# A change to a kernel

A Trainium2 kernel in Tile. Each change is traced through the code before it is run; then its result is given, and at the end why.

## The inputs

From the reference program:

~~~python
kernel_name = 'mk_gnn_preln_d1_gnn_r8_98e71b'
_drawn_inputs = setup_inputs
def setup_inputs(seed: int=0):
    np.random.seed(seed)
    _w = jnp.asarray
    def _rec_inputs():
        import jax
        import jax.numpy as jnp
        _gk = jax.random.key(seed)
        x = -0.0005121 + 1.001 * jax.random.normal(jax.random.fold_in(_gk, 1), (12500, 64), jnp.float32)
        _s = jax.random.randint(jax.random.fold_in(_gk, 2), (100000,), 0, 12500, jnp.int32)
        _d = jax.random.randint(jax.random.fold_in(_gk, 3), (100000,), 0, 12500, jnp.int32)
        _loop = jnp.arange(12500, dtype=jnp.int32)
        src = jnp.concatenate([_s, _d, _loop])
        dst = jnp.concatenate([_d, _s, _loop])
        _o = jnp.argsort(dst, stable=True)
        src = src[_o]
        dst = dst[_o]
        edge_weight1 = jax.random.uniform(jax.random.fold_in(_gk, 12), (212500, 1), jnp.float32, 0.0, 0.999999)
        return (x, src, dst, edge_weight1)
    x, src, dst, edge_weight1 = _rec_inputs()
    def _L0_gnn_setup():
        import jax, jax.numpy as jnp
        import numpy as np
        N_NODES = 6250
        N_EDGES = 100000
        NODE_NF = 64
        HIDDEN_NF = 128
        def _linear_params(key, fan_in, fan_out):
            kw, kb = jax.random.split(key)
            bound = 1.0 / np.sqrt(fan_in)
            W = jax.random.uniform(kw, (fan_in, fan_out), minval=-bound, maxval=bound, dtype=jnp.float32)
            b = jax.random.uniform(kb, (fan_out,), minval=-bound, maxval=bound, dtype=jnp.float32)
            return (W, b)
        key = jax.random.key(seed)
        ks = jax.random.split(key, 8)
        h = jax.random.normal(ks[0], (N_NODES, NODE_NF), dtype=jnp.float32)
        row = jax.random.randint(ks[1], (N_EDGES,), 0, N_NODES)
        col = jax.random.randint(ks[2], (N_EDGES,), 0, N_NODES)
        dist = jax.random.uniform(ks[3], (N_EDGES, 1), dtype=jnp.float32)
        eW1, eb1 = _linear_params(ks[4], 2 * NODE_NF + 1, HIDDEN_NF)
        eW2, eb2 = _linear_params(ks[5], HIDDEN_NF, HIDDEN_NF)
        nW1, nb1 = _linear_params(ks[6], HIDDEN_NF + NODE_NF, HIDDEN_NF)
        nW2, nb2 = _linear_params(ks[7], HIDDEN_NF, NODE_NF)
        return {'h': h, 'row': row, 'col': col, 'dist': dist, 'eW1': eW1, 'eb1': eb1, 'eW2': eW2, 'eb2': eb2, 'nW1': nW1, 'nb1': nb1, 'nW2': nW2, 'nb2': nb2}
    _L0_gnn_all = _L0_gnn_setup()
    _L0_gnn_in = {k: v for k, v in _L0_gnn_all.items() if k in ('eW1', 'eb1', 'eW2', 'eb2', 'nW1', 'nb1', 'nW2', 'nb2')}
    del _L0_gnn_all
    return {'x': x, 'src': src, 'dst': dst, 'edge_weight1': edge_weight1, 'L0_gnn_eW1': _L0_gnn_in['eW1'], 'L0_gnn_eb1': _L0_gnn_in['eb1'], 'L0_gnn_eW2': _L0_gnn_in['eW2'], 'L0_gnn_eb2': _L0_gnn_in['eb2'], 'L0_gnn_nW1': _L0_gnn_in['nW1'], 'L0_gnn_nb1': _L0_gnn_in['nb1'], 'L0_gnn_nW2': _L0_gnn_in['nW2'], 'L0_gnn_nb2': _L0_gnn_in['nb2']}
def setup_inputs(seed=0):
    import zlib
    import numpy as np
    out = dict(_drawn_inputs(seed))
    spreads = {}
    factors = {'edge_weight1': 43.543, 'L0_gnn_eb1': 2.706, 'L0_gnn_nb1': 4.602}
    for name, (base, spread) in spreads.items():
        noise = np.random.default_rng([zlib.crc32(name.encode()), seed]).standard_normal(out[name].shape)
        drawn = base * np.exp(spread * noise) if base else spread * noise
        out[name] = jnp.asarray(drawn.astype(out[name].dtype))
    for name, factor in factors.items():
        out[name] = (out[name] * factor).astype(out[name].dtype)
    return out
~~~

## The kernel

This version passes the check below. Parts that the changes do not touch are left out, as marked.

~~~python
import itertools
from contextlib import ExitStack
import concourse.bass as bass
import concourse.tile as tile
from concourse import mybir
from concourse._compat import with_exitstack
from concourse.masks import make_identity
F32 = mybir.dt.float32
F16 = mybir.dt.float16
BF16 = mybir.dt.bfloat16
I32 = mybir.dt.int32
AF = mybir.ActivationFunctionType
OP = mybir.AluOpType
AX = mybir.AxisListType
PSUM = bass.MemoryType.PSUM
DRAM = bass.MemoryType.DRAM
P = 128
L = 125
WL = 58
STEP = 25
SPAN = 3 * STEP + WL
FEW = 12
HB = 64
BLK = 1024
HALF = BLK // 2
TB = BLK // P
PAIR = 2 * BLK
G = 4
W = 144
EPS = 1e-5
LEVELS = [(1, 18, 0), (1, 32, 0), (2, 58, 32), (2, 79, 96), (2, 101, 96), (2, 123, 96), (2, 145, 96), (2, 165, 128)]
LEVELS += [(1, 184, 0), (1, 194, 32), (1, 202, 96), (1, 208, 128)]
ENDS = [P * sum(n for n, _, _ in LEVELS[: w + 1]) for w in range(len(LEVELS))]
SURE = [end - spare for end, (_, _, spare) in zip(ENDS, LEVELS)]
ROWS = ENDS[-1]
CAP = ROWS // P
FIRST = 4
ZP, ZB = 96, 5
FILL0, FILL_EACH, FILL_LATE = 22, 2, 8
AFTER = mybir.DependencyInfo(mybir.DependencyClass.Sync, mybir.DependencyReason.DATA)
def rows_of(ap, parts):
    return bass.AP(tensor=ap.tensor, offset=ap.offset, ap=[[0, parts], [1, ap.shape[-1]]])
@with_exitstack
def tile_gnn(ctx: ExitStack, tc: tile.TileContext, x, src, dst, ew, eW1, eb1, eW2, eb2, nW1, nb1, nW2, nb2, out):
    nc = tc.nc
    N, D = x.shape
    H = eW2.shape[0]
    E = src.shape[0]
    assert D == 64 and H == P and N % L == 0
    NB = N // L
    assert NB % G == 0 and NB <= P
    NP = -(-E // PAIR)
    LAST = E - (NP - 1) * PAIR
    PAD = PAIR - LAST
    assert LEVELS[-1][1] == -(-E // BLK) and PAD < BLK and PAD % FEW == 0 and (-PAD) % HALF >= FEW
    const = ctx.enter_context(tc.tile_pool(name="const", bufs=1))
    dram = ctx.enter_context(tc.tile_pool(name="dram", bufs=1, space=DRAM))
    q = dram.tile([(NB * CAP + 1) * P, W], F32, name="q")
    zeros = const.tile([ZP, P * G * W // ZP], F32, name="zeros")
# ... lines 60 to 63 left out
        for w, (_, _, spare) in enumerate(LEVELS)
        for r in range(SURE[w], ENDS[w], P)
        for B in range(0, NB // G, ZB)
# ... lines 67 to 69 left out
    def fill(w, B, r):
        part = quads[B : B + ZB, r * G * W : min(r + P, ENDS[w]) * G * W].rearrange("b (r n) -> r b n", r=ZP)
        i = nc.scalar.dma_start(part, zeros[:, None, : part.shape[-1]].to_broadcast(list(part.shape))).ins
        for group in ("rows", "loads"):
            tc.declare_no_dep(i, group=group, reason="rows of ranks that lie before the empty slots")
        tc.add_to_no_dep_group(f"fills{w}", i)
        filled[w].append(i.name)
    def rows16(dma, to, of):
        for part in (slice(0, 112), slice(112, L)):
            dma(to[part], of[part])
    CH = 12
    NE, EARLY = 16, 30
    x_rows = x.rearrange("(l b) d -> l b d", b=NB)
    ident = const.tile([P, P], F32, name="ident")
    make_identity(nc, ident)
    identb = const.tile([P, P], BF16, name="identb")
    nc.vector.tensor_copy(identb, ident)
    part_i = const.tile([P, 1], I32, name="part_i")
    nc.gpsimd.iota(part_i, pattern=[[0, 1]], base=0, channel_multiplier=1)
    part = const.tile([P, 1], F32, name="part")
    nc.vector.tensor_copy(part, part_i)
    part1 = const.tile([P, 1], F32, name="part1")
    nc.vector.tensor_scalar(part1, part, 1.0, None, op0=OP.add)
    nodes_i = const.tile([P, L], I32, name="nodes_i")
    nc.gpsimd.iota(nodes_i, pattern=[[1, L]], base=1, channel_multiplier=0)
    ahead_i = const.tile([P, P], I32, name="ahead_i")
    nc.gpsimd.iota(ahead_i, pattern=[[1, P]], base=0, channel_multiplier=-1)
    early_i = const.tile([P, TB, TB], I32, name="early_i")
    nc.gpsimd.iota(early_i, pattern=[[1, TB], [-1, TB]], base=0, channel_multiplier=0)
    nodes1 = const.tile([P, L], F32, name="nodes1")
    nc.vector.tensor_copy(nodes1, nodes_i)
    w1 = const.tile([P, 2, H], F32, name="w1")
    w1n = const.tile([P, H], F32, name="w1n")
# ... lines 103 to 106 left out
    eb1b = const.tile([P, H], F32, name="eb1b")
    nc.gpsimd.dma_start(eb1b, rows_of(eb1, P))
    w1d = const.tile([P, H], F32, name="w1d")
    nc.gpsimd.dma_start(w1d, rows_of(eW1[2 * D : 2 * D + 1, :], P))
    w2 = const.tile([P, H], F32, name="w2")
    nc.gpsimd.dma_start(w2, eW2)
    w1g = const.tile([P, H], F32, name="w1g")
    nc.gpsimd.dma_start(w1g, nW1[D:, :])
    w2n = const.tile([P, D], F32, name="w2n")
    nc.gpsimd.dma_start(w2n, nW2)
    nb1c = const.tile([P, 1], F32, name="nb1c")
    nc.gpsimd.dma_start(nb1c, bass.AP(tensor=nb1.tensor, offset=nb1.offset, ap=[[1, P], [1, 1]]))
    b2r = const.tile([1, G, H], F32, name="b2r")
    nc.gpsimd.dma_start(b2r, bass.AP(tensor=eb2.tensor, offset=eb2.offset, ap=[[0, 1], [0, G], [1, H]]))
    eb2r = b2r[:, 0, :]
    nb2b = const.tile([P, D], F32, name="nb2b")
    nc.gpsimd.dma_start(nb2b, rows_of(nb2, P))
    same = const.tile([P, 1], F32, name="same")
    plus = const.tile([P, 1], F32, name="plus")
# ... lines 126 to 129 left out
    ones = const.tile([1, P], F32, name="ones")
    nc.vector.memset(ones, 1.0)
    before = const.tile([P, P], BF16, name="before")
    nc.vector.tensor_scalar(before, ahead_i, 0.0, float(G), op0=OP.is_gt, op1=OP.mult)
    every = const.tile([P, P], BF16, name="every")
    nc.vector.memset(every, float(G))
    early = const.tile([P, TB, TB], F32, name="early")
    nc.vector.tensor_scalar(early, early_i, 0.0, float(G), op0=OP.is_gt, op1=OP.mult)
    bad = const.tile([P, 2], F32, name="bad")
    nc.vector.memset(bad, 0.0)
    ta = dram.tile([P * NB, H], F32, name="ta")
    tb = dram.tile([P * NB, H], F32, name="tb")
    dests = dram.tile([NP, 2, 2, HALF], BF16, name="dests")
    tb0 = dram.tile([P * NE, H], F32, name="tb0")
    ta_buckets, tb_buckets = (t.rearrange("(l b) f -> l b f", b=NB) for t in (ta, tb))
    def product(s, hr, ps, tag, to):
        abs_ = []
        for a in range(2):
            half = slice(a * D, (a + 1) * D)
            ab = ps.tile([P, G // 2, H], F32, name="ab", tag=tag)
            for i in range(G // 2):
                nc.tensor.matmul(ab[:, i], hr[half, i, :], w1[half, s, :], start=True, stop=True)
            abs_.append(ab)
        for a in range(2):
            nc.scalar.copy(to.rearrange("l (i a) h -> l a i h", a=2)[:, a], abs_[a])
    hd = dram.tile([P, NB // 2, P], F32, name="hd")
    bkE = const.tile([P, 2 * TB, NP], F32, name="bkE")
    locE = const.tile([P, 2 * TB, NP], F32, name="locE")
    offE = const.tile([P, 2 * TB, NP], F32, name="offE")
    base_i = const.tile([1, NP], I32, name="base_i")
    NW = 3
    wins = [const.tile([P, 2, 2, H], F32, name=f"win{i}") for i in range(NW)]
    for win in wins:
        nc.vector.memset(win, 0.0)
    def extra_rows(dma):
        for win in wins:
            for i, row in enumerate((eW1[2 * D : 2 * D + 1, :], eb1)):
                of = bass.AP(tensor=row.tensor, offset=row.offset, ap=[[0, 1], [0, 2], [1, H]])
                for a in range(2):
                    at = a * HB + WL + i
                    dma(win[at : at + 1, :, a, :], of)
    out_rows = out.rearrange("(l b) d -> l b d", b=NB)
    def nodes_in(B, sb):
        b = B * G
        xr = sb.tile([L, G, D], F32, name="xr")
        rows16(nc.sync.dma_start, xr, x_rows[:, b : b + G, :])
        nc.gpsimd.tensor_tensor(xr, xr, nb2b[:L, None, :].to_broadcast([L, G, D]), op=OP.add)
        hr = sb.tile([P, G // 2, P], F32, name="hrn")
        nc.sync.dma_start(hr, hd[:, b // 2 : b // 2 + G // 2, :])
        return xr, hr
    def nodes(B, xr, hr, ps, sb, tag):
        b = B * G
        zs = sb.tile([P, 2, G // 2, L], F32, name="zs")
        z = [ps.tile([P, G // 2, L], F32, name="z", tag=tag) for _ in range(2)]
        for a in range(2):
            nc.tensor.matmul(z[a], w1g, aggT[:, b + a : b + G : 2, :], start=True, stop=False)
        for a in range(2):
            half = slice(a * D, (a + 1) * D)
            nc.tensor.matmul(z[a], w1n[half, :], hr[half, :, :L], start=False, stop=True)
        for a in range(2):
            nc.scalar.activation(zs[:, a], z[a], AF.Silu, bias=nb1c)
        yield
        o = ps.tile([L, G, D], F32, name="o", tag=tag)
        for t in range(G):
            nc.tensor.matmul(o[:, t, :], zs[:, t % 2, t // 2, :], w2n, start=True, stop=True)
        yield
        os_ = sb.tile([L, G, D], F32, name="os")
        nc.vector.tensor_tensor(os_, o, xr, op=OP.add)
        yield
        rows16(nc.sync.dma_start, out_rows[:, b : b + G, :], os_)
    NQ = 4
    ld = ctx.enter_context(tc.tile_pool(name="ld", bufs=2))
    wk = ctx.enter_context(tc.tile_pool(name="wk", bufs=2))
    cnt = ctx.enter_context(tc.tile_pool(name="cnt", bufs=1))
    qsp = ctx.enter_context(tc.tile_pool(name="qs", bufs=8))
    top = ctx.enter_context(tc.tile_pool(name="to", bufs=4))
    with ExitStack() as work:
        mm = work.enter_context(tc.tile_pool(name="mm", bufs=4, space=PSUM))
        p2p = work.enter_context(tc.tile_pool(name="p2", bufs=2, space=PSUM))
        sgp = work.enter_context(tc.tile_pool(name="sg", bufs=2, space=PSUM))
        work.enter_context(
            tc.manual_schedule(
                engines={mybir.EngineType.PE, mybir.EngineType.DVE, mybir.EngineType.Activation, mybir.EngineType.SP}
            )
        )
        base = cnt.tile([P, NB], F32, name="base")
        nc.vector.memset(base, -1.0)
        full = cnt.tile([P, NB], F32, name="full")
        mine = cnt.tile([P, TB, NB], F32, name="mine")
        blk, lists = {}, {}
        nblocks = -(-E // BLK)
        needed = [min(w for w, (_, end, _) in enumerate(LEVELS) if s < end) for s in range(nblocks)]
        def load_rows(s):
            if s < nblocks:
                p, g = s // 2, s % 2
                if g == 0:
                    bc = ld.tile([P, 2, HALF], BF16, name="bc")
# ... lines 227 to 234 left out
        def windows(p):
            table, end = (tb, NB * P) if 2 * p >= EARLY else (tb0, NE * P) if p else (tb0[: G * P], G * P)
            assert 2 * p < EARLY or len(done_b) == NB // G
            at = nc.sync.value_load(base_i[:, p : p + 1], min_val=0, max_val=end - SPAN)
            for a in range(2):
                rows = table[bass.ds(at, SPAN), :]
                of = [[H, WL], [2 * STEP * H, 2], [1, H]]
                of = bass.AP(tensor=rows.tensor, offset=rows.offset + a * STEP * H, ap=of)
                nc.sync.dma_start(wins[p % NW][a * HB : a * HB + WL, :, a, :], of)
        def load(s):
            if s < nblocks:
                p, g = s // 2, s % 2
                if g == 0:
                    if p != 1:
                        windows(p)
                    lists[p][1] = ld.tile([P, 2, HALF], F32, name="pick")
                blk[s] += [wins[p % NW][:, g], lists[p][1][:, g]]
            if s:
                load_rows(s + 1)
# ... lines 254 to 268 left out
        def count(s):
            if s < nblocks:
# ... lines 271 to 274 left out
                oh = wk.tile([P, TB, NB], BF16, name="oh")
# ... lines 276 to 281 left out
                each = wk.tile([P, NB], BF16, name="each")
# ... lines 283 to 297 left out
            if limits:
                u = wk.tile([P, NB], F32, name="u")
                v = wk.tile([P, 1], F32, name="v")
# ... lines 301 to 308 left out
            here = mm.tile([P, 2, NB], F32, name="here", tag="mm")
            nc.tensor.matmul(here[:, 0], before, each, start=True, stop=True)
            nc.tensor.matmul(here[:, 1], every, each, start=True, stop=True)
            if g == 0:
# ... lines 313 to 315 left out
                eq = wk.tile(wide, F32, name="eq")
# ... lines 317 to 320 left out
                pre = wk.tile([P, 2 * TB], F32, name="pre")
# ... lines 322 to 327 left out
            rank = wk.tile([P, TB], F32, name="rank")
            nc.vector.tensor_reduce(rank, mine, AX.X, OP.add)
            to = top.tile([P, TB], I32, name="to")
# ... lines 331 to 335 left out
        def send(s):
            p, g = s // 2, s % 2
            assert p in scaled
            _, win, pick, to = blk.pop(s)
            n = min(BLK, E - s * BLK)
            nt = -(-n // P)
            yield
            two = [2 if G + t < nt else 1 for t in range(min(G, nt))]
            qps = [mm.tile([P, 2, 2, H], F32, name="qp", tag="mm") for _ in range(2)]
            for t, k in enumerate(two):
                nc.tensor.matmul(
                    qps[t // 2][:, t % 2, :k], pick[:, t * P : (t + 1) * P], win[:, :k], start=True, stop=True
                )
            parts = []
            for i, qp in enumerate(qps):
                qs = qsp.tile([P, 2, 2, W], F32, name="qs")
                mine = [(t, k) for t, k in enumerate(two) if t // 2 == i]
                same = [(slice(0, 2), 2)] if mine == [(2 * i, 2), (2 * i + 1, 2)] else [
                    (slice(t % 2, t % 2 + 1), k) for t, k in mine
                ]
                for ts, k in same:
                    nc.scalar.copy(qs[:, ts, :k, :H], qp[:, ts, :k, :])
                parts.append((i, same, qs))
            for i, same, qs in parts:
                places = locE[:, g * TB : (g + 1) * TB, p].rearrange("p (a i t) -> p i t a", a=2, i=2)
                for ts, k in same:
                    at = places[:, i, ts, :k]
                    nc.scalar.copy(qs[:, ts, :k, H:], at[:, :, :, None].to_broadcast(list(at.shape) + [W - H]))
                for a in range(2):
                    for t in range(2 * i, 2 * i + 2):
                        j = a * G + t
                        if j >= nt:
                            continue
                        k = min(P, n - j * P)
                        ins = nc.gpsimd.indirect_dma_start(
                            out=q[:],
                            out_offset=bass.IndirectOffsetOnAxis(ap=to[:k, j : j + 1], axis=0),
                            in_=qs[:k, t % 2, a, :],
                            in_offset=None,
                        ).ins
                        tc.declare_no_dep(ins, group="rows", reason="each edge has a row of its own")
                        tc.declare_no_dep(ins, group="loads", reason="loaded ranks were full before")
                        for w in filled:
                            if s < ready_at[w]:
                                tc.declare_no_dep(ins, group=f"fills{w}", reason="ranks before the empty slots")
                            for zeroed in filled[w] if s >= ready_at[w] else []:
                                tc.add_manual_dep(ins, zeroed, AFTER)
                        tc.add_to_no_dep_group("rows", ins)
                        tc.add_to_no_dep_group(f"rows{needed[s]}", ins)
                        last_rows[s] = ins
                yield
        last_rows = {}
        def send_all(s0, s1):
            for s in range(s0, s1):
                load(s + 2)
                i, rest = divmod(s - FILL0, FILL_EACH)
                if rest == 0 and 0 <= i < len(fills):
                    fill(*fills[i])
                for j, _ in enumerate(itertools.zip_longest(send(s), count(s + 1))):
                    pending[needed[s]] -= j == PIECES - 1
                    yield
        batches = [(w, B, n) for w, (n, _, _) in enumerate(LEVELS) for B in range(NB // G)]
        steps = [(w, B, n, g) for w, B, n in batches for g in range(n)]
        PIECES = 1 + TB // G
        pending = [needed.count(w) for w in range(len(LEVELS))]
        batch, st = {}, {}
        most = max(n for _, _, n in batches)
        def fetch(i):
            if i >= len(batches):
                return
            c, B, n = batches[i]
            assert not any(pending[: c + 1])
            while B not in done_a:
                next(feed)
            at = B * G * ROWS + G * (ENDS[c] - n * P)
            qt = ld2.tile([P, G * most, W], F32, name="qt")
            ins = nc.sync.dma_start(
                qt[:, : G * n, :].rearrange("p j w -> p (j w)"),
                q[at : at + G * n * P, :].rearrange("(p j) w -> p (j w)", p=P),
            ).ins
            for later in range(c + 1, len(LEVELS)):
                tc.declare_no_dep(ins, group=f"rows{later}", reason="these ranks were full before")
            tc.add_manual_dep(ins, last_rows[LEVELS[c][1] - 1].name, AFTER)
            tc.add_to_no_dep_group("loads", ins)
            a = ld2.tile([P, G, H], F32, name="a")
            nc.sync.dma_start(a, ta_buckets[:, B * G : B * G + G])
            batch[c, B] = [qt, a, None]
            if c == len(LEVELS) - 1:
                node_in[B] = nodes_in(B, ndp[0])
        def of(k):
            c, B, n, g = steps[k]
            return batch[c, B], [((g * G + t) % n * G + (g * G + t) // n, (g * G + t) // n) for t in range(G)]
        def s_lr(k):
            (qt, _, _), tiles = of(k)
            loc = qt.rearrange("p j w -> p (j w)").bitcast(BF16)
            lr = mm.tile([P, G, P], F32, name="lr", tag="mm")
            for t, (j, _) in enumerate(tiles):
                at = 2 * (j * W + H) + 1
                nc.tensor.matmul(lr[:L, t, :], loc[:, at : at + 1].to_broadcast([P, L]), identb, start=True, stop=True)
            st[k] = {"lr": lr}
        def s_one_t(k):
            oneT = wk.tile([L, G, P], F32, name="oneT")
            nc.vector.tensor_scalar(oneT, st[k].pop("lr")[:L], part1[:L, :], None, op0=OP.is_equal)
            st[k]["oneT"] = oneT
        def s_pt(k):
            (qt, a, _), tiles = of(k)
            oneT = st[k].pop("oneT")
            pt = mm.tile([P, G, P], F32, name="pt", tag="mm")
            for t, (j, _) in enumerate(tiles):
                nc.tensor.matmul(
                    pt[:, t, :], qt[:, j, :H], ident, is_transpose=True, start=t == 0, stop=False, skip_group_check=True
                )
            for b, same in itertools.groupby(range(G), lambda t: tiles[t][1]):
                same = list(same)
                cols = slice(same[0], same[-1] + 1)
                nc.tensor.matmul(
                    pt[:, cols, :], a[:L, b, :], oneT[:, cols, :], start=False, stop=True, skip_group_check=True
                )
            e1 = wk.tile([P, G, P], F32, name="e1")
            nc.scalar.activation(e1, pt, AF.Silu)
            st[k]["e1"] = e1
        def s_one(k):
            (qt, _, _), tiles = of(k)
            c, B, n, g = steps[k]
            wide = [P, G // n, n, L]
            loc = qt[:, : G * n, H : H + 1].rearrange("p (j b) w -> p b j w", b=G)
            one = wk.tile([P, G, L], F32, name="one")
            nc.vector.tensor_tensor(
                one.rearrange("p (b j) l -> p b j l", j=n),
                nodes1[:, None, None, :].to_broadcast(wide),
                loc[:, tiles[0][1] : tiles[0][1] + G // n].to_broadcast(wide),
                op=OP.is_equal,
            )
            st[k]["one"] = one
            if g == n - 1:
                fetch(c * (NB // G) + B + NQ)
        def s_bias(k):
            p2 = p2p.tile([P, G, H], F32, name="p2")
            nc.scalar.copy(p2, b2f)
            st[k]["p2"] = p2
        def s_p2(k):
            e1, p2 = st[k].pop("e1"), st[k].pop("p2")
            for t in range(G):
                nc.tensor.matmul(
                    p2[:, t, :], e1[:, t, :], w2, start=False, stop=t == G - 1, skip_group_check=True
                )
            e2 = wk.tile([P, G, H], F32, name="e2")
            nc.scalar.activation(e2, p2, AF.Silu)
            st[k]["e2"] = e2
        def s_seg(k):
            c, B, n, g = steps[k]
            item, tiles = of(k)
            if g == 0:
                item[2] = sgp.tile([P, G, L], F32, name="seg")
            e2, one = st[k].pop("e2"), st[k].pop("one")
            for t, (j, b) in enumerate(tiles):
                nc.tensor.matmul(item[2][:, b, :], e2[:, t, :], one[:, t, :], start=j < G, stop=j >= G * (n - 1))
        def s_add(k):
            c, B, n, g = steps[k]
            if g < n - 1:
                return
            v = aggT[:, B * G : B * G + G, :]
            seg = batch.pop((c, B))[2]
            if c == 0:
                nc.vector.tensor_copy(v, seg)
            else:
                nc.vector.tensor_tensor(v, v, seg, op=OP.add)
            if c == len(LEVELS) - 1:
                tails.append(nodes(B, *node_in.pop(B), mm, ndp[1], "mm"))
        tails, node_in = [], {}
        turn = [
            (s_pt, 1), (s_add, -2), (s_one_t, 2), None, (s_bias, 1), (s_p2, 0), (s_one, 0), None, (s_seg, -1), None, (s_lr, 3), None,
        ]
        hooks = sum(1 for s in turn if s is None)
        def norm(xs, n):
            xs = xs[:, :n, :]
            wide = [P, n, D]
            mean = fp.tile([P, NE], F32, name="mean")[:, :n]
            nc.vector.tensor_reduce(mean, xs, AX.X, OP.add)
            nc.vector.tensor_scalar(mean, mean, 1.0 / D, None, op0=OP.mult)
            cen = fp1.tile([P, NE, D], F32, name="cen")[:, :n]
# ... lines 517 to 519 left out
            var = fp.tile([P, NE], F32, name="var")[:, :n]
# ... lines 521 to 527 left out
        def turned(xs, g):
            ht = mm.tile([P, G // 2, P], F32, name="ht", tag="mm")
            for i in range(G // 2):
                nc.tensor.transpose(
                    ht[:, i, :], xs[:, g + 2 * i : g + 2 * i + 2, :].rearrange("p j d -> p (j d)"), ident
                )
            hr = fp.tile([P, G // 2, P], F32, name="hr")
            nc.scalar.copy(hr, ht)
            return hr
        def first_rows(g):
            hr = turned(x0, g)
            yield
            got = fp.tile([P, G, H], F32, name="got")
            product(1, hr, mm, "mm", got)
            yield
            nc.scalar.dma_start(tb0.rearrange("(j p) f -> p j f", p=P)[:, g : g + G, :], got)
            yield
        def loaded(b0, n, xs):
            for part_ in (slice(0, 112), slice(112, L)):
                nc.sync.dma_start(xs[part_, :n, :], x_rows[part_, b0 : b0 + n, :])
            yield
        def normed(b0, n, xs):
            yield from norm(xs, n)
            yield
            ready.add(b0)
        def products(b0, g, xs):
# ... lines 554 to 557 left out
            rows_a = fp.tile([P, G, H], F32, name="rows_a")
# ... lines 559 to 563 left out
            got = fp.tile([P, G, H], F32, name="got")
# ... lines 565 to 569 left out
        def turns(todo, width):
            todo, doing = [x if type(x) is tuple else (None, x) for x in todo], []
            while todo or doing:
                if todo and len(doing) < width and (todo[0][0] is None or todo[0][0] in ready):
                    doing.append(todo.pop(0)[1])
                for d in list(doing):
                    if next(d, 0) == 0:
                        doing.remove(d)
                    else:
                        yield
        def destinations():
            lim = lp.tile([NP, 1], F32, name="lim")
            nc.vector.tensor_scalar(lim, part[:NP], EARLY / 2 - 0.5, float((NB - NE) * P), op0=OP.is_gt, op1=OP.mult)
            nc.vector.tensor_scalar(lim, lim, float(NE * P - SPAN), None, op0=OP.add)
            few = lp.tile([NP, 1], F32, name="few")
# ... lines 585 to 600 left out
            lot = mm.tile([1, NP], F32, name="lot", tag="mm")
# ... lines 602 to 604 left out
        def by_edges():
            for k0 in range(0, 2 * TB, 4):
                tr = mm.tile([P, 4, NP], F32, name="tr", tag="mm")
                for k in range(4):
                    nc.tensor.transpose(tr[:, k, :], sf[:, (k0 + k) * P : (k0 + k + 1) * P], ident[:NP, :NP])
                nc.scalar.add(srcE[:, k0 : k0 + 4, :], tr, float(NB + 1))
                yield
        def sources(p0, p1):
# ... lines 613 to 620 left out
            if p1 == NP:
                end = (nblocks - 1) % 2 * TB
                nt, k = divmod(E - (nblocks - 1) * BLK, P)
                over = lp.tile([P, 1], F32, name="over")
# ... lines 625 to 629 left out
        def scale(p0, p1):
            v = bkE[:, :, p0:p1]
            q4 = lp.tile([P, 2 * TB, p1 - p0], F32, name="q4", tag=f"q4{p0}")
            nc.vector.tensor_scalar(q4, v, 0.5 - G / 2 - 1.0, 1.0 / G, op0=OP.add, op1=OP.mult)
            nc.vector.tensor_scalar(q4, q4, float(3 * 2**22), None, op0=OP.add)
            yield
            nc.vector.tensor_scalar(q4, q4, -float(3 * 2**22), None, op0=OP.add)
            nc.vector.scalar_tensor_tensor(offE[:, :, p0:p1], q4, float(ROWS * G - G), v, op0=OP.mult, op1=OP.add)
            scaled.update(range(p0, p1))
        def checks():
            ends = lp.tile([NP, 2, 4], F32, name="ends")
            for i, (op, sign, limit) in enumerate(((OP.max, 1.0, WL - 0.5), (OP.min, -1.0, 0.5))):
                nc.vector.tensor_reduce(ends[:, i, :], fv, AX.X, op)
                nc.vector.tensor_tensor(ends[:, i, :], ends[:, i, :], lo, op=OP.subtract)
                nc.vector.tensor_scalar(ends[:, i, :], ends[:, i, :], sign, limit, op0=OP.mult, op1=OP.is_gt)
                yield
            nc.vector.tensor_reduce(bad[:NP, 0:1], ends.rearrange("p i g -> p (i g)"), AX.X, OP.max)
            yield
        def groups():
            starts = list(range(0, NB, CH))
            size = lambda b0: min(CH, NB - b0)
            of = [(b0, size(b0), xss[i % len(xss)]) for i, b0 in enumerate(starts)]
            todo = [loaded(*of[0]), loaded(*of[1]), normed(*of[0])]
            for i, b0 in enumerate(starts):
                if i + 2 < len(starts):
                    todo.append((b0, loaded(*of[i + 2])))
                todo += [(b0, products(b0, g, of[i][2])) for g in range(0, size(b0), G)]
                if i + 1 < len(starts):
                    todo.insert(len(todo) - size(b0) // G + 1, normed(*of[i + 1]))
            return todo
        done_a, done_b, ready, scaled = [], [], set(), set()
        feeding = ExitStack()
        fp = feeding.enter_context(tc.tile_pool(name="fp", bufs=3, side="right"))
        fp1 = feeding.enter_context(tc.tile_pool(name="fp1", bufs=1, side="right"))
        xss = [fp1.tile([P, CH, D], F32, name=f"xs{i}") for i in range(3)]
        for xs in xss:
            nc.gpsimd.memset(xs, 0.0)
        with tc.tile_pool(name="lists", bufs=1, side="right") as lp:
            x0 = lp.tile([P, NE, D], F32, name="x0")
            x0_rows = x[: NE * P, :].rearrange("(j p) d -> p j d", p=P)
            nc.sync.dma_start(x0[:, :G, :], x0_rows[:, :G, :])
            srcR = lp.tile([NP, PAIR], I32, name="srcR")
            dstR = lp.tile([NP, PAIR], I32, name="dstR")
            f, sf = (lp.tile([NP, PAIR], F32, name=n) for n in ("f", "sf"))
            srcE = lp.tile([P, 2 * TB, NP], F32, name="srcE")
            fv = f.rearrange("p (g e) -> p g e", e=HALF)
            lo = lp.tile([NP, 4], F32, name="lo")
            rowsD = lp.tile([NP, 2, 2, HALF], BF16, name="rowsD")
# ... lines 678 to 721 left out
            for _ in sending:
                for _ in range(4):
                    next(feed, None)
        aggp = ctx.enter_context(tc.tile_pool(name="aggp", bufs=1))
        aggT = aggp.tile([P, NB, L], F32, name="aggT")
        b2f = aggp.tile([P, G, H], F32, name="b2f")
        for _ in range(2):
            p2 = p2p.tile([P, G, H], F32, name="p2")
            nc.tensor.matmul(p2, ones, b2r, start=True, stop=True)
            nc.scalar.copy(b2f, p2)
        ld2 = work.enter_context(tc.tile_pool(name="ld2", bufs=NQ))
        ndp = []
        pieces = send_all(2 * FIRST, nblocks)
        LEAD = 3 * PIECES
        total = PIECES * (nblocks - 2 * FIRST)
        goal_of = lambda w: min(PIECES * (LEVELS[w][1] - 2 * FIRST) + LEAD, total)
        for done in range(1, goal_of(0) + 1):
            next(pieces)
            for _ in range(3):
                next(feed, None)
        for i in range(NQ):
            fetch(i)
        first = -3
        marks = [(0, goal_of(0))]
        for w in range(1, len(LEVELS)):
            start = w * (NB // G) - NQ
            by = sum(x[2] for x in batches[: start + 1]) - 2
            marks.append((hooks * (by - first), goal_of(w)))
        at = 0
        for k in range(first, len(steps) + 2):
            for s in turn:
                if s is None:
                    while len(marks) > 1 and at >= marks[1][0]:
                        marks.pop(0)
                    if len(marks) > 1:
                        (t0, n0), (t1, n1) = marks[:2]
                        goal = n0 + (n1 - n0) * (at + 1 - t0) / (t1 - t0)
                        while done + 1 <= goal + 0.001:
                            next(pieces, None)
                            done += 1
                    at += 1
                    for _ in range(2):
                        if not ndp and next(feed, 0) == 0:
                            feeding.close()
                            for name, bufs in (("nd_in", NQ + 2), ("nd", 2)):
                                ndp.append(work.enter_context(tc.tile_pool(name=name, bufs=bufs, side="right")))
                    if tails and next(tails[0], 0) == 0:
                        tails.pop(0)
                else:
                    f, ahead = s
                    if 0 <= k + ahead < len(steps):
                        f(k + ahead)
        for t in tails:
            for _ in t:
                pass
    flag_i = const.tile([1, 1], I32, name="flag_i")
    with tc.tile_pool(name="fl", bufs=1) as fl, tc.tile_pool(name="flp", bufs=1, space=PSUM) as flp:
        fp = flp.tile([1, P], F32, name="fp")
        s = fl.tile([P, 1], F32, name="s")
        nc.vector.tensor_tensor(s, bad[:, 0:1], bad[:, 1:2], op=OP.add)
        nc.tensor.transpose(fp, s, ident)
        m = fl.tile([1, 1], F32, name="m")
# ... lines 784 to 786 left out
    with tc.If(flag > 0):
        general_sums(tc, N, E, NB, H, src, dst, ew, ta, tb, aggT, w1d, eb1b, w2, ident, ones, eb2r, part)
        with tc.tile_pool(name="fin", bufs=2) as fin, tc.tile_pool(name="fps", bufs=4, space=PSUM) as fps:
# ... lines 790 to 792 left out
def general_sums(tc, N, E, NB, H, src, dst, ew, ta, tb, aggT, w1d, eb1b, w2, ident, ones, eb2r, part):
    nc = tc.nc
    NR = -(-(N + P) // P)
    ET = E // P
    with ExitStack() as ctx:
        gd = ctx.enter_context(tc.tile_pool(name="gd", bufs=1, space=DRAM))
        gc = ctx.enter_context(tc.tile_pool(name="gc", bufs=1))
        gw = ctx.enter_context(tc.tile_pool(name="gw", bufs=1))
        gp = ctx.enter_context(tc.tile_pool(name="gp", bufs=1, space=PSUM))
        sums = gd.tile([NR * P, H], F32, name="sums")
        zero = gc.tile([P, H], F32, name="zero")
# ... lines 804 to 807 left out
        diff = gc.tile([P, P], I32, name="diff")
        nc.gpsimd.iota(diff, pattern=[[1, P]], base=0, channel_multiplier=-1)
        before = gc.tile([P, P], F32, name="before")
        nc.vector.tensor_scalar(before, diff, 0.0, None, op0=OP.is_lt)
        spare = gc.tile([P, 1], F32, name="spare")
        nc.vector.tensor_scalar(spare, part, float(N), None, op0=OP.add)
        def tile_of(at, n):
            col = lambda v: v[bass.ds(at, n)].rearrange("(p o) -> p o", o=1)
            si = gw.tile([P, 1], I32, name="si")
            nc.sync.dma_start(si[:n], col(src))
            di = gw.tile([P, 1], I32, name="di")
            nc.sync.dma_start(di[:n], col(dst))
            w = gw.tile([P, 1], F32, name="w")
            nc.sync.dma_start(w[:n], ew[bass.ds(at, n), :])
            pre = gw.tile([P, H], F32, name="gpre")
            nc.vector.tensor_scalar(pre[:n], w1d[:n], w[:n], None, op0=OP.mult)
            nc.vector.tensor_tensor(pre[:n], pre[:n], eb1b[:n], op=OP.add)
            for k, (idx, table) in enumerate(((si, ta[:]), (di, tb[:]))):
                got = gw.tile([P, H], F32, name=f"got{k}")
# ... lines 827 to 833 left out
            sf = gw.tile([P, 1], F32, name="gsf")
            nc.vector.tensor_copy(sf[:n], si[:n])
            srow = gp.tile([P, P], F32, name="srow")
            nc.tensor.transpose(srow[:n, :n], sf[:n].to_broadcast([n, n]), ident[:n, :n])
            same = gw.tile([P, P], F32, name="same")
            nc.vector.tensor_tensor(same[:n, :n], srow[:n, :n], sf[:n].to_broadcast([n, n]), op=OP.is_equal)
            scr = gw.tile([P, P], F32, name="scr")
            nc.vector.tensor_tensor(scr[:n, :n], same[:n, :n], before[:n, :n], op=OP.mult)
            off = gw.tile([P, 1], F32, name="off")
            nc.vector.tensor_reduce(off[:n], scr[:n, :n], AX.X, OP.max)
            to = gw.tile([P, 1], F32, name="gto")
            nc.vector.tensor_tensor(to[:n], spare[:n], sf[:n], op=OP.subtract)
            nc.vector.tensor_tensor(to[:n], to[:n], off[:n], op=OP.mult)
            ti = gw.tile([P, 1], I32, name="gti")
            nc.vector.tensor_tensor(ti[:n], to[:n], sf[:n], op=OP.add)
            pt = gp.tile([P, P], F32, name="gpt")
            nc.tensor.transpose(pt[:, :n], pre[:n], ident[:n, :n])
            e1 = gw.tile([P, P], F32, name="ge1")
            nc.scalar.activation(e1[:, :n], pt[:, :n], AF.Silu)
            p2 = gp.tile([P, H], F32, name="gp2")
            nc.tensor.matmul(p2[:n], ones[:, :n], eb2r, start=True, stop=False)
            nc.tensor.matmul(p2[:n], e1[:, :n], w2, start=False, stop=True)
            e2 = gw.tile([P, H], F32, name="ge2")
            nc.scalar.activation(e2[:n], p2[:n], AF.Silu)
            ps = gp.tile([P, H], F32, name="gps")
            nc.tensor.matmul(ps[:n], same[:n, :n], e2[:n], start=True, stop=True)
            add = gw.tile([P, H], F32, name="gadd")
# ... lines 861 to 872 left out
        for b in range(NB):
            sb = gw.tile([L, H], F32, name="sb")
            nc.sync.dma_start(sb, sums[: NB * L, :].rearrange("(l b) d -> l b d", b=NB)[:, b, :])
            tp = gp.tile([P, L], F32, name="tp")
            nc.tensor.transpose(tp, sb, ident[:L, :L])
            nc.scalar.copy(aggT[:, b, :], tp)
_INS = [
# ... lines 880 to 882 left out
_OUTS = [((12500, 64), "float32")]
def kernel(**inputs):
# ... lines 885 to 891 left out
    for name in _INS:
        a = _np.ascontiguousarray(inputs[name])
        arrays[f"in_{name}_dram"] = a
        args.append(nc.dram_tensor(f"in_{name}_dram", a.shape, _mybir.dt.from_np(a.dtype), kind="ExternalInput").ap())
    for i, (shape, dtype) in enumerate(_OUTS):
        dt = _mybir.dt.from_np(_np.dtype(dtype))
        args.append(nc.dram_tensor(f"out_{i}_dram", shape, dt, kind="ExternalOutput").ap())
# ... lines 899 to 903 left out
~~~

## The check

Each version is built for the chip and then run in the instruction-level simulator with its race detector on. The run must end, and the outputs must be finite and agree with the reference within bounds. A version can fail by a data race, a semaphore race, a deadlock, NaN or inf, wrong values, a read of memory that it has not written, or a refusal by the build. The simulator fills memory that was never written with NaN and refuses most reads of bytes that still belong to an earlier tile. Tile gives a tile its slot at its first write; tiles of one tag take their slots in the order in which the code first writes them, while other ready work may be reordered; a deadlock over slots is found when the kernel is built.

## Change 1, to the kernel above

~~~diff
--- before.py
+++ after.py
@@ -29,8 +29,8 @@
 W = 144
 EPS = 1e-5
 LEVELS = [(1, 18, 0), (1, 32, 0), (2, 58, 32), (2, 79, 96), (2, 101, 96), (2, 123, 96), (2, 145, 96), (2, 165, 128)]
-LEVELS += [(1, 184, 0), (1, 194, 32), (1, 202, 96), (1, 208, 128)]
-ENDS = [P * sum(n for n, _, _ in LEVELS[: w + 1]) for w in range(len(LEVELS))]
+LEVELS += [(1, 184, 0), (1, 194, 32), (1, 202, 96), (0.5, 205, 64), (0.5, 208, 64)]
+ENDS = [int(P * sum(n for n, _, _ in LEVELS[: w + 1])) for w in range(len(LEVELS))]
 SURE = [end - spare for end, (_, _, spare) in zip(ENDS, LEVELS)]
 ROWS = ENDS[-1]
 CAP = ROWS // P
@@ -197,7 +197,7 @@
         nc.vector.tensor_tensor(os_, o, xr, op=OP.add)
         yield
         rows16(nc.sync.dma_start, out_rows[:, b : b + G, :], os_)
-    NQ = 4
+    NQ, NH = 4, 3
     ld = ctx.enter_context(tc.tile_pool(name="ld", bufs=2))
     wk = ctx.enter_context(tc.tile_pool(name="wk", bufs=2))
     cnt = ctx.enter_context(tc.tile_pool(name="cnt", bufs=1))
@@ -394,36 +394,57 @@
                 for j, _ in enumerate(itertools.zip_longest(send(s), count(s + 1))):
                     pending[needed[s]] -= j == PIECES - 1
                     yield
-        batches = [(w, B, n) for w, (n, _, _) in enumerate(LEVELS) for B in range(NB // G)]
-        steps = [(w, B, n, g) for w, B, n in batches for g in range(n)]
+        batches = []
+        for w, (n, _, _) in enumerate(LEVELS):
+            m = 2 if n < 1 else 1
+            batches += [(w, B, n, min(m, NB // G - B)) for B in range(0, NB // G, m)]
+        number = {(w, B): i for i, (w, B, _, _) in enumerate(batches)}
+        steps = [(w, B, n, g) for w, B, n, _ in batches for g in range(max(1, n))]
         PIECES = 1 + TB // G
         pending = [needed.count(w) for w in range(len(LEVELS))]
         batch, st = {}, {}
-        most = max(n for _, _, n in batches)
+        most = max(n for _, _, n, _ in batches)
         def fetch(i):
             if i >= len(batches):
                 return
-            c, B, n = batches[i]
+            c, B, n, m = batches[i]
             assert not any(pending[: c + 1])
-            while B not in done_a:
+            while any(b not in done_a for b in range(B, B + m)):
                 next(feed)
-            at = B * G * ROWS + G * (ENDS[c] - n * P)
             qt = ld2.tile([P, G * most, W], F32, name="qt")
-            ins = nc.sync.dma_start(
-                qt[:, : G * n, :].rearrange("p j w -> p (j w)"),
-                q[at : at + G * n * P, :].rearrange("(p j) w -> p (j w)", p=P),
-            ).ins
+            rows = G * int(n * P)
+            for b in range(B, B + m):
+                at = b * G * ROWS + G * ENDS[c] - rows
+                if n < 1:
+                    for h in range(2):
+                        part_ = q[at : at + rows, :].rearrange("(r h j) w -> r h (j w)", h=2, j=2)[:, h, :]
+                        to = qt[h * HB : (h + 1) * HB, 2 * (b - B) : 2 * (b - B) + 2, :]
+                        load_ready(c, nc.sync.dma_start(to.rearrange("p j w -> p (j w)"), part_).ins)
+                else:
+                    to = qt[:, : G * n, :].rearrange("p j w -> p (j w)")
+                    load_ready(c, nc.sync.dma_start(to, q[at : at + rows, :].rearrange("(p j) w -> p (j w)", p=P)).ins)
+            a = (ld2 if m == 1 else ld3[0]).tile([P, m * G, H], F32, name=f"a{m}")
+            nc.sync.dma_start(a, ta_buckets[:, B * G : (B + m) * G])
+            batch[c, B] = [qt, a, None]
+        fetched = [0, number[len(LEVELS) - 1, 0]]
+        def fetch_to(i):
+            while fetched[0] < len(batches) and fetched[0] <= i + (NQ if batches[fetched[0]][3] == 1 else NH):
+                fetch(fetched[0])
+                fetched[0] += 1
+            while fetched[1] < min(fetched[0], i + NH):
+                _, B, _, m = batches[fetched[1]]
+                for b in range(B, B + m):
+                    node_in[b] = nodes_in(b, ndp[0])
+                fetched[1] += 1
+        def load_ready(c, ins):
             for later in range(c + 1, len(LEVELS)):
                 tc.declare_no_dep(ins, group=f"rows{later}", reason="these ranks were full before")
             tc.add_manual_dep(ins, last_rows[LEVELS[c][1] - 1].name, AFTER)
             tc.add_to_no_dep_group("loads", ins)
-            a = ld2.tile([P, G, H], F32, name="a")
-            nc.sync.dma_start(a, ta_buckets[:, B * G : B * G + G])
-            batch[c, B] = [qt, a, None]
-            if c == len(LEVELS) - 1:
-                node_in[B] = nodes_in(B, ndp[0])
         def of(k):
             c, B, n, g = steps[k]
+            if n < 1:
+                return batch[c, B], [(t, None) for t in range(2 * batches[number[c, B]][3])]
             return batch[c, B], [((g * G + t) % n * G + (g * G + t) // n, (g * G + t) // n) for t in range(G)]
         def s_lr(k):
             (qt, _, _), tiles = of(k)
@@ -435,7 +456,8 @@
             st[k] = {"lr": lr}
         def s_one_t(k):
             oneT = wk.tile([L, G, P], F32, name="oneT")
-            nc.vector.tensor_scalar(oneT, st[k].pop("lr")[:L], part1[:L, :], None, op0=OP.is_equal)
+            nt = len(of(k)[1])
+            nc.vector.tensor_scalar(oneT[:, :nt], st[k].pop("lr")[:L, :nt], part1[:L, :], None, op0=OP.is_equal)
             st[k]["oneT"] = oneT
         def s_pt(k):
             (qt, a, _), tiles = of(k)
@@ -445,63 +467,88 @@
                 nc.tensor.matmul(
                     pt[:, t, :], qt[:, j, :H], ident, is_transpose=True, start=t == 0, stop=False, skip_group_check=True
                 )
-            for b, same in itertools.groupby(range(G), lambda t: tiles[t][1]):
+            nt = len(tiles)
+            for t, h in itertools.product(range(nt), range(2)) if steps[k][2] < 1 else ():
+                cols = slice(h * HB, (h + 1) * HB)
+                b = t // 2 * G + 2 * h + t % 2
+                nc.tensor.matmul(
+                    pt[:, t, cols], a[:L, b, :], oneT[:, t, cols], start=False, stop=True, skip_group_check=True
+                )
+            for b, same in itertools.groupby(range(G), lambda t: tiles[t][1]) if steps[k][2] >= 1 else ():
                 same = list(same)
                 cols = slice(same[0], same[-1] + 1)
                 nc.tensor.matmul(
                     pt[:, cols, :], a[:L, b, :], oneT[:, cols, :], start=False, stop=True, skip_group_check=True
                 )
             e1 = wk.tile([P, G, P], F32, name="e1")
-            nc.scalar.activation(e1, pt, AF.Silu)
+            nc.scalar.activation(e1[:, :nt], pt[:, :nt], AF.Silu)
             st[k]["e1"] = e1
         def s_one(k):
             (qt, _, _), tiles = of(k)
             c, B, n, g = steps[k]
+            one = wk.tile([P, G, L], F32, name="one")
+            st[k]["one"] = one
+            if n < 1:
+                nt = len(tiles)
+                nc.vector.tensor_tensor(
+                    one[:, :nt],
+                    nodes1[:, None, :].to_broadcast([P, nt, L]),
+                    qt[:, :nt, H : H + 1].to_broadcast([P, nt, L]),
+                    op=OP.is_equal,
+                )
+                fetch_to(number[c, B])
+                return
             wide = [P, G // n, n, L]
             loc = qt[:, : G * n, H : H + 1].rearrange("p (j b) w -> p b j w", b=G)
-            one = wk.tile([P, G, L], F32, name="one")
             nc.vector.tensor_tensor(
                 one.rearrange("p (b j) l -> p b j l", j=n),
                 nodes1[:, None, None, :].to_broadcast(wide),
                 loc[:, tiles[0][1] : tiles[0][1] + G // n].to_broadcast(wide),
                 op=OP.is_equal,
             )
-            st[k]["one"] = one
             if g == n - 1:
-                fetch(c * (NB // G) + B + NQ)
+                fetch_to(number[c, B])
         def s_bias(k):
             p2 = p2p.tile([P, G, H], F32, name="p2")
             nc.scalar.copy(p2, b2f)
             st[k]["p2"] = p2
         def s_p2(k):
             e1, p2 = st[k].pop("e1"), st[k].pop("p2")
-            for t in range(G):
+            nt = len(of(k)[1])
+            for t in range(nt):
                 nc.tensor.matmul(
-                    p2[:, t, :], e1[:, t, :], w2, start=False, stop=t == G - 1, skip_group_check=True
+                    p2[:, t, :], e1[:, t, :], w2, start=False, stop=t == nt - 1, skip_group_check=True
                 )
             e2 = wk.tile([P, G, H], F32, name="e2")
-            nc.scalar.activation(e2, p2, AF.Silu)
+            nc.scalar.activation(e2[:, :nt], p2[:, :nt], AF.Silu)
             st[k]["e2"] = e2
         def s_seg(k):
             c, B, n, g = steps[k]
             item, tiles = of(k)
             if g == 0:
-                item[2] = sgp.tile([P, G, L], F32, name="seg")
+                item[2] = [sgp.tile([P, G, L], F32, name="seg") for _ in range(batches[number[c, B]][3])]
             e2, one = st[k].pop("e2"), st[k].pop("one")
+            for t, h in itertools.product(range(len(tiles)), range(2)) if n < 1 else ():
+                rows = slice(h * HB, (h + 1) * HB)
+                nc.tensor.matmul(
+                    item[2][t // 2][:, 2 * h + t % 2, :], e2[rows, t, :], one[rows, t, :], start=True, stop=True
+                )
+            if n < 1:
+                return
             for t, (j, b) in enumerate(tiles):
-                nc.tensor.matmul(item[2][:, b, :], e2[:, t, :], one[:, t, :], start=j < G, stop=j >= G * (n - 1))
+                nc.tensor.matmul(item[2][0][:, b, :], e2[:, t, :], one[:, t, :], start=j < G, stop=j >= G * (n - 1))
         def s_add(k):
             c, B, n, g = steps[k]
             if g < n - 1:
                 return
-            v = aggT[:, B * G : B * G + G, :]
-            seg = batch.pop((c, B))[2]
-            if c == 0:
-                nc.vector.tensor_copy(v, seg)
-            else:
-                nc.vector.tensor_tensor(v, v, seg, op=OP.add)
-            if c == len(LEVELS) - 1:
-                tails.append(nodes(B, *node_in.pop(B), mm, ndp[1], "mm"))
+            for b, seg in enumerate(batch.pop((c, B))[2], B):
+                v = aggT[:, b * G : b * G + G, :]
+                if c == 0:
+                    nc.vector.tensor_copy(v, seg)
+                else:
+                    nc.vector.tensor_tensor(v, v, seg, op=OP.add)
+                if c == len(LEVELS) - 1:
+                    tails.append(nodes(b, *node_in.pop(b), mm, ndp[1], "mm"))
         tails, node_in = [], {}
         turn = [
             (s_pt, 1), (s_add, -2), (s_one_t, 2), None, (s_bias, 1), (s_p2, 0), (s_one, 0), None, (s_seg, -1), None, (s_lr, 3), None,
@@ -730,7 +777,7 @@
             nc.tensor.matmul(p2, ones, b2r, start=True, stop=True)
             nc.scalar.copy(b2f, p2)
         ld2 = work.enter_context(tc.tile_pool(name="ld2", bufs=NQ))
-        ndp = []
+        ndp, ld3 = [], []
         pieces = send_all(2 * FIRST, nblocks)
         LEAD = 3 * PIECES
         total = PIECES * (nblocks - 2 * FIRST)
@@ -739,13 +786,12 @@
             next(pieces)
             for _ in range(3):
                 next(feed, None)
-        for i in range(NQ):
-            fetch(i)
+        fetch_to(-1)
         first = -3
         marks = [(0, goal_of(0))]
         for w in range(1, len(LEVELS)):
-            start = w * (NB // G) - NQ
-            by = sum(x[2] for x in batches[: start + 1]) - 2
+            start = number[w, 0] - NQ
+            by = sum(max(1, x[2]) for x in batches[: start + 1]) - 2
             marks.append((hooks * (by - first), goal_of(w)))
         at = 0
         for k in range(first, len(steps) + 2):
@@ -763,10 +809,12 @@
                     for _ in range(2):
                         if not ndp and next(feed, 0) == 0:
                             feeding.close()
-                            for name, bufs in (("nd_in", NQ + 2), ("nd", 2)):
+                            for name, bufs in (("nd_in", 2 * NH + 2), ("nd", 2)):
                                 ndp.append(work.enter_context(tc.tile_pool(name=name, bufs=bufs, side="right")))
-                    if tails and next(tails[0], 0) == 0:
-                        tails.pop(0)
+                            ld3.append(work.enter_context(tc.tile_pool(name="ld3", bufs=NH, side="right")))
+                    for _ in range(min(2, len(tails))):
+                        if tails and next(tails[0], 0) == 0:
+                            tails.pop(0)
                 else:
                     f, ahead = s
                     if 0 <= k + ahead < len(steps):
~~~

### Trace

1. The hunks, in order.
- LEVELS and ENDS: the last level splits into (0.5, 205, 64) and (0.5, 208, 64); ENDS uses int.
- NH = 3 joins NQ = 4.
- `batches` carries m; `number`, `fetch_to` and `load_ready` are new. qt is loaded in two partition halves, and `a` moves to tags a1 (ld2) and a2 (ld3).
- `s_one_t`, `s_pt`, `s_one`, `s_p2`: operands are cut to nt, with a branch for n < 1.
- `s_seg`: one or two `seg` tiles in pool sg, with K = 64 matmuls for n < 1.
- `s_add`: a loop over the segs.
- The prologue, marks, nd_in (6 to 8 bufs), ld3 (3 bufs) and the rate of tails change.

2. Levels. The first eleven sum to 17, so ENDS[10] = 2176, ENDS[11] = int(2240.0), ENDS[12] = 2304. ROWS = 2304 and CAP = 18 are unchanged. SURE is 2176 and 2240. Each new fill spans 64 ranks: 64·4·144/96 = 384 columns, inside zeros' 768. The fills rise from 45 to 50, the last at s = 22 + 98 = 120, well before block 205. The code of `count` that uses the limits is left out. The printed lines are consistent.

3. Batches. Levels 0 to 10 give 25 each, numbers 0 to 274. Level 11 gives 13 (275 to 287) and level 12 gives 288 to 300; the last of each has B = 24, m = 1. `range(max(1, n))` is one step for 0.5. `most` is the integer 2, so qt keeps 8·144 columns. `G * n` is used only with n of 1 or 2.

4. Does the half load agree with its readers? A row within a quad is rank·4 + bucket. For n < 1, rows = 256 and "(r h j) w" gives row 4r + 2h + j. Rank r of bucket 2h + j goes to partition 64h + r, column 2(b − B) + j. `s_pt` takes `a[:L, t // 2 * G + 2 * h + t % 2]` for columns 64h to 64h + 63, the same bucket. `s_seg` writes `item[2][t // 2][:, 2 * h + t % 2, :]`, again the same. With t = 3, h = 1 that is quad B + 1, bucket 3. For B = 24 only t = 0 and 1 exist, columns 0 and 1, both loaded. The indices hold.

5. Are unwritten bytes read? oneT, e1, e2 and one are written and read to :nt. `lr` is written for each t in tiles and read to :nt. pt is transposed for each t and then added. p2 is wholly written by the b2f copy. Each seg gets columns {0, 1} from h = 0 and {2, 3} from h = 1, so it is complete before `s_add`. Nothing unwritten is read.

6. Can sends be late for a fetch? PIECES = 3 and total = 600. goal_of(11) = min(3·197 + 9, 600) = 600, due at start 275 − 4 = 271; the first level 11 fetch happens at batch 272. Level 12 starts at 284 and is fetched from 285. The assertion on pending holds by these numbers.

7. Slots. `fetch_to(-1)` fetches 0 to 3. At batch i, m = 2 fetches reach i + 3. `a` of batch i was last read by `s_pt`, one step ahead of `s_one`, so ld3's three slots hold i + 1 to i + 3. nd_in at batch i holds quads of i − 1 to i + 2, eight in all; those of i − 2 are released by queued tails whose inputs were loaded earlier on SP, so they need no later SP transfer. sg has two slots: `s_add` of the previous batch precedes the next `s_seg`, so two segs fit. No cycle is visible.

8. Space. On the left, approximate printed tiles: const 39840, ld 12288, wk 21056 without eq, cnt 4032, qs 18432, to 128, aggp 52064, ld2 26624; sum 174464. On the right: nd_in 8·2048 = 16384, nd 6080, ld3 3·4096 = 12288; sum 34752. The total is 209216 against about 212800. eq's shape and any other left-out tiles decide the remaining 3600 or so, so this stays open but is not shown to fail. PSUM stays at 4 + 2 + 2 banks.

9. New K = 64 matmuls in `s_seg`. For batch 275, the order on TensorE is:
- t = 0, h = 0: `e2[0:64, 0]`, `one[0:64, 0]` into seg 0, column block 0;
- t = 0, h = 1: `e2[64:128, 0]`, `one[64:128, 0]` into seg 0, column block 2;
- t = 1: blocks 1 and 3 of the same seg.

One seg is 4·125·4 = 2000 bytes, a single bank. Does `start=True` of the second clear a partial sum? It clears bits and not data, and each block has just one matmul, so nothing is lost by the flags.

10. Do the two row halves run one after the other? Their operands start at partitions 0 and 64, so they occupy row tiles (0, 0) and (64, 0). The Trainium skill's TensorE page says such tiles run concurrently, starting about 4 ns apart. Both outputs cover all 128 partitions of one bank. The skill's PSUM page says different row tiles may not access one PSUM bank at the same time, that software must synchronise them, and that two such writes into one bank × quadrant raise the collision error. Disjoint columns do not help.

11. Does any line separate them? The Tile dependency between two TensorE instructions is queue order alone, which does not cover different row tiles. The loop `for t, h in itertools.product(range(len(tiles)), range(2))` puts h = 0 and h = 1 back to back with no full-height matmul between them. In-order completion does not exclude overlap while both stream 125 columns. The split halves elsewhere use separate banks: `product` makes a fresh `ab` tile for each a, and `nodes` keeps `z[a]` apart. In `s_seg` both halves share `item[2][t // 2]`. The conflict stands, for all 26 batches of levels 11 and 12.

12. Other new matmuls. `s_pt` contracts over `a[:L]` and `oneT` with 125 rows from partition 0, which reaches all four row groups like the transposes before it, so no row-tile pair arises. The `s_lr` and `s_p2` matmuls use all 128 rows.

13. Weighing. Layout, batch numbers, slots and send goals close; SBUF space is narrow and not settled by printed lines. The fault met in the run is in `s_seg`: adjacent matmuls from row tiles 0 and 64 write one PSUM bank with nothing between them, on every schedule. The forecast is a PSUM bank conflict at the first half-level batch, with a refusal for space as the lesser risk.

Verdict before the run: it fails with a data race (chance of passing: 8 in 100).

### Result

The version deadlocked.

~~~text
DeadlockException: Deadlock detected!
Tile xr_29763 (needed by I-29764, InstDMACopy from kernel.py::79) is waiting for a slot of tag 'xr' (without tag= or offset=, a tile's tag is its name) of pool 'nd_in' (bufs=8); all of that tag's slots are held by xr_29447, xr_29498, xr_29504, xr_29575, xr_29581, xr_29660, xr_29666, xr_29757.
Tile os_29837 (needed by I-29838, InstTensorTensor from kernel.py::197) is waiting for a slot of tag 'os' (without tag= or offset=, a tile's tag is its name) of pool 'nd' (bufs=2); all of that tag's slots are held by os_29738, os_29795.
If the tiles on a line above must be live at the same time, raise bufs= for their tag or give some of them another tag.
  line 947, in kernel: with _tile.TileContext(nc) as tc:
~~~

## Trying a fix

The message has the load of xr_29763 waiting in `nd_in` and the add into os_29837 waiting in `nd`. Step 7 counted too few quads. At `s_one(i)`, `fetch_to` loads node inputs of batch i + 2, while the tails of batch i - 2 have not added: five batches of two quads, ten xr for 8 bufs. xr_29757 can take the slot that the add into os_29795 frees. xr_29763 then needs xr_29447, freed by the add into os_29837. That add needs os_29738 stored, but the store is issued at the hook after `s_one`, behind xr_29763's load on SP. The line at fault is `while fetched[1] < min(fetched[0], i + NH):`. A repair must keep at most four batches live; two more buffers would cost 4096 bytes against step 8's 3600 or so.

~~~diff
--- before.py
+++ after.py
@@ -432,5 +432,5 @@
                 fetch(fetched[0])
                 fetched[0] += 1
-            while fetched[1] < min(fetched[0], i + NH):
+            while fetched[1] < min(fetched[0], i + NH - 1):
                 _, B, _, m = batches[fetched[1]]
                 for b in range(B, B + m):
~~~

Node inputs then reach batch i + 1, so i - 2 to i + 1 are live: eight quads in eight slots. The add of batch i - 3's second quad precedes these loads at the first hook, and its os slot needs only earlier stores. Batch 300 is still loaded before its `s_add`. Space is unchanged. The remaining risk is the bank shared by row tiles in `s_seg`, or another fault that the deadlock hid; neither is touched. Chance of passing: 77 in 100.

The patched version failed with a data race.

~~~text
PsumBankConflict: PSUM bank conflict (core 0): PE WRITE(seg_28817) and the earlier PE WRITE(seg_28817) both use PSUM bank 7, partitions 0-31, and nothing orders them: the earlier instruction is PE instruction #11634 and engine PE is only synchronized with PE instructions through #11605. PSUM collision: two Tensor Engine matmuls from different row tiles (stationary operands at SBUF partitions 0 and 64, tiling mode 64x128) write the same PSUM bank quadrant (partitions 0-127 and 0-127) without ordering. The PE array runs different row tiles of one tiling mode concurrently; on trn2 this is NRT error 1004 (PSUM_COLLISION) at 4 or more fp32 columns per matmul and silently wrong sums at 1-2 columns. Order the two with a semaphore wait, or put them on different banks. (neuron-cc's scheduler fences such pairs, in a pass concourse does not run; Tile serializes the accesses to each PSUM bank.)
[cut]
~~~

### A second try, on top of the first

The deadlock is gone, and the fault that it hid now shows, the one that steps 10 and 11 named. The message, cut at its end, has two PE writes of seg_28817 into bank 7 from stationary operands at partitions 0 and 64, with PE synchronized only through #11605 and the earlier write at #11634. In `s_seg` both halves of `e2[rows, t, :]` go to `item[2][t // 2]`, one seg for one quad, back to back. Queue order does not order two row tiles. A repair has to put the halves in different banks. One seg for each half instead of each quad needs no third buffer: seg h takes column t for t up to 3, which is 2000 bytes. `s_add` then has to add column pair b - B of seg h to buckets 2h and 2h + 1 of quad b.

~~~diff
--- before.py
+++ after.py
@@ -527,10 +527,10 @@
             item, tiles = of(k)
             if g == 0:
-                item[2] = [sgp.tile([P, G, L], F32, name="seg") for _ in range(batches[number[c, B]][3])]
+                item[2] = [sgp.tile([P, G, L], F32, name="seg") for _ in range(2 if n < 1 else 1)]
             e2, one = st[k].pop("e2"), st[k].pop("one")
             for t, h in itertools.product(range(len(tiles)), range(2)) if n < 1 else ():
                 rows = slice(h * HB, (h + 1) * HB)
                 nc.tensor.matmul(
-                    item[2][t // 2][:, 2 * h + t % 2, :], e2[rows, t, :], one[rows, t, :], start=True, stop=True
+                    item[2][h][:, t, :], e2[rows, t, :], one[rows, t, :], start=True, stop=True
                 )
             if n < 1:
@@ -542,10 +542,16 @@
             if g < n - 1:
                 return
-            for b, seg in enumerate(batch.pop((c, B))[2], B):
+            segs = batch.pop((c, B))[2]
+            for b in range(B, B + batches[number[c, B]][3]):
                 v = aggT[:, b * G : b * G + G, :]
                 if c == 0:
-                    nc.vector.tensor_copy(v, seg)
+                    nc.vector.tensor_copy(v, segs[0])
+                elif n < 1:
+                    cols = slice(2 * (b - B), 2 * (b - B) + 2)
+                    for h, seg in enumerate(segs):
+                        half = aggT[:, b * G + 2 * h : b * G + 2 * h + 2, :]
+                        nc.vector.tensor_tensor(half, half, seg[:, cols, :], op=OP.add)
                 else:
-                    nc.vector.tensor_tensor(v, v, seg, op=OP.add)
+                    nc.vector.tensor_tensor(v, v, segs[0], op=OP.add)
                 if c == len(LEVELS) - 1:
                     tails.append(nodes(b, *node_in.pop(b), mm, ndp[1], "mm"))
~~~

Each bank of `sg` now receives one row tile only, and the next batch's segs wait for the adds that read the old ones. Two segs fit two slots because `s_add` of the previous batch comes before `s_seg`, also around the two single-quad batches, where only columns 0 and 1 are written and read. PSUM and SBUF totals stay. What could remain is a wrong value or a race in parts that no run has reached. Chance of passing: 84 in 100.

The patched version passed the check.

The pass confirms both tries together; the run between already showed the deadlock gone. The patched version was not run on a chip. The patch cures both faults and gives up one batch of lead for node inputs. "must keep at most four batches live" is too strong: a third `os` slot also breaks the cycle. "has to put the halves in different banks": the message also allows a semaphore wait. "one row tile only": earlier levels write both banks full-height.

## Why change 1 failed

The first rule is the message's: a tile waits while all slots of its tag are held, here across SP and DVE, whose order `manual_schedule` fixes. In the original kernel 7 quads met 6 slots, but each batch had one quad and its output was traced before the next load.

The second rule is the one step 10 takes from the skill: two row tiles of one tiling mode may not write one bank × quadrant unordered. Before the change each `seg` matmul contracted over all 128 rows, so `s_seg` had no such pair.

On a chip. The build stops while the instructions are being ordered, so no program exists and nothing reaches a chip.

The trace in hindsight. Step 7 went wrong: "those of i − 2 are released by queued tails whose inputs were loaded earlier on SP, so they need no later SP transfer". Inputs were checked, but the output side of `os_` was not. The count before it, "nd_in at batch i holds quads of i − 1 to i + 2, eight in all", was also false, and "No cycle is visible" and step 13's claim that the slots close fall with it. Walking `min(2, len(tails))` over four hooks per turn, with eight generator calls per pair of quads and one call only in a hook that finds a single tail, shows the tails slip until output transfers are traced after the loads. Numbering each turn by the batch of its `s_one`, the cycle first closes in turn 292. The adds that the loads of turns 290 and 291 wait for find an `os` slot that is unused or freed by a store traced before those loads.

Step 13 therefore ranked a run fault first although the build never finished. Steps 10 and 11, which found that fault, hold: the run after the first fix reported it. The patched version does not have it. Step 8 left space open; no message names a lack of it, and the patched version builds and passes.

To carry over. When a change loads more tiles per batch ahead of a tail, count the live tiles at the load in traced order. If they exceed `bufs`, follow every slot the releasing instruction itself needs, down to output transfers queued behind that load on the same engine. When it also splits a contraction into row halves, give each half its own PSUM bank or order the two.
